# First-trip weight staging: moving the splits of the dense, pair and second-layer weights between the preamble and supertile 0, with the sync-queue loads reordered to match

A Trainium2 kernel in raw Bass, reviewed for correctness before it was run.

## The reference

~~~python
import numpy as np
import jax
import jax.numpy as jnp
def _softmax(x, axis=-1):
    return jax.nn.softmax(x, axis=axis)
def _gelu(x):
    return jax.nn.gelu(x, approximate=True)
def _silu(x):
    return jax.nn.silu(x)
def _sigmoid(x):
    return jax.nn.sigmoid(x)
def _layernorm(x, axis=-1, eps=1e-05):
    m = jnp.mean(x, axis=axis, keepdims=True)
    v = jnp.var(x, axis=axis, keepdims=True)
    return (x - m) / jnp.sqrt(v + eps)
def _scatter_add(tgt, idx, src, axis=0):
    return tgt.at[idx].add(src)
def _segment_sum(src, seg, n):
    return jax.ops.segment_sum(src, seg, n)
kernel_name = 'mk_dlrm_tower_d1_rec_r8_695d39'
def setup_inputs(seed: int=0):
    np.random.seed(seed)
    _w = jnp.asarray
    def _rec_inputs():
        import jax
        import jax.numpy as jnp
        _tk = jax.random.key(seed)
        ids = jnp.stack([jax.random.randint(jax.random.fold_in(_tk, 200 + f), (2048,), 0, v, jnp.int32) for f, v in enumerate([1000, 1250, 1250, 1000, 12500, 125000, 1250, 12500, 1250, 1000, 1250, 12500, 1000, 12500, 12500, 12500, 1000, 12500, 12500, 1000, 1250, 1000, 1000, 1000, 1250, 1000])], axis=1)
        tbl_0 = 0.05 * jax.random.normal(jax.random.fold_in(_tk, 500 + 0), (1000, 128), jnp.float32)
        tbl_1 = 0.05 * jax.random.normal(jax.random.fold_in(_tk, 500 + 1), (1250, 128), jnp.float32)
        tbl_2 = 0.05 * jax.random.normal(jax.random.fold_in(_tk, 500 + 2), (1250, 128), jnp.float32)
        tbl_3 = 0.05 * jax.random.normal(jax.random.fold_in(_tk, 500 + 3), (1000, 128), jnp.float32)
        tbl_4 = 0.05 * jax.random.normal(jax.random.fold_in(_tk, 500 + 4), (12500, 128), jnp.float32)
        tbl_5 = 0.05 * jax.random.normal(jax.random.fold_in(_tk, 500 + 5), (125000, 128), jnp.float32)
        tbl_6 = 0.05 * jax.random.normal(jax.random.fold_in(_tk, 500 + 6), (1250, 128), jnp.float32)
        tbl_7 = 0.05 * jax.random.normal(jax.random.fold_in(_tk, 500 + 7), (12500, 128), jnp.float32)
        tbl_8 = 0.05 * jax.random.normal(jax.random.fold_in(_tk, 500 + 8), (1250, 128), jnp.float32)
        tbl_9 = 0.05 * jax.random.normal(jax.random.fold_in(_tk, 500 + 9), (1000, 128), jnp.float32)
        tbl_10 = 0.05 * jax.random.normal(jax.random.fold_in(_tk, 500 + 10), (1250, 128), jnp.float32)
        tbl_11 = 0.05 * jax.random.normal(jax.random.fold_in(_tk, 500 + 11), (12500, 128), jnp.float32)
        tbl_12 = 0.05 * jax.random.normal(jax.random.fold_in(_tk, 500 + 12), (1000, 128), jnp.float32)
        tbl_13 = 0.05 * jax.random.normal(jax.random.fold_in(_tk, 500 + 13), (12500, 128), jnp.float32)
        tbl_14 = 0.05 * jax.random.normal(jax.random.fold_in(_tk, 500 + 14), (12500, 128), jnp.float32)
        tbl_15 = 0.05 * jax.random.normal(jax.random.fold_in(_tk, 500 + 15), (12500, 128), jnp.float32)
        tbl_16 = 0.05 * jax.random.normal(jax.random.fold_in(_tk, 500 + 16), (1000, 128), jnp.float32)
        tbl_17 = 0.05 * jax.random.normal(jax.random.fold_in(_tk, 500 + 17), (12500, 128), jnp.float32)
        tbl_18 = 0.05 * jax.random.normal(jax.random.fold_in(_tk, 500 + 18), (12500, 128), jnp.float32)
        tbl_19 = 0.05 * jax.random.normal(jax.random.fold_in(_tk, 500 + 19), (1000, 128), jnp.float32)
        tbl_20 = 0.05 * jax.random.normal(jax.random.fold_in(_tk, 500 + 20), (1250, 128), jnp.float32)
        tbl_21 = 0.05 * jax.random.normal(jax.random.fold_in(_tk, 500 + 21), (1000, 128), jnp.float32)
        tbl_22 = 0.05 * jax.random.normal(jax.random.fold_in(_tk, 500 + 22), (1000, 128), jnp.float32)
        tbl_23 = 0.05 * jax.random.normal(jax.random.fold_in(_tk, 500 + 23), (1000, 128), jnp.float32)
        tbl_24 = 0.05 * jax.random.normal(jax.random.fold_in(_tk, 500 + 24), (1250, 128), jnp.float32)
        tbl_25 = 0.05 * jax.random.normal(jax.random.fold_in(_tk, 500 + 25), (1000, 128), jnp.float32)
        _rk = jax.random.fold_in(_tk, 7)
        r_dense_features = -0.000520686 + 1.00062 * jax.random.normal(jax.random.fold_in(_rk, 101), (2048, 128), jnp.float32)
        W_top1 = 0.0405887 * jax.random.normal(jax.random.fold_in(_tk, 801), (607, 512), jnp.float32)
        W_top2 = 0.0441942 * jax.random.normal(jax.random.fold_in(_tk, 802), (512, 256), jnp.float32)
        W_top3 = 0.0625 * jax.random.normal(jax.random.fold_in(_tk, 803), (256, 1), jnp.float32)
        b_top1 = jnp.zeros((512,), jnp.float32)
        b_top2 = jnp.zeros((256,), jnp.float32)
        return (r_dense_features, ids, tbl_0, tbl_1, tbl_2, tbl_3, tbl_4, tbl_5, tbl_6, tbl_7, tbl_8, tbl_9, tbl_10, tbl_11, tbl_12, tbl_13, tbl_14, tbl_15, tbl_16, tbl_17, tbl_18, tbl_19, tbl_20, tbl_21, tbl_22, tbl_23, tbl_24, tbl_25, W_top1, b_top1, W_top2, b_top2, W_top3)
    r_dense_features, ids, tbl_0, tbl_1, tbl_2, tbl_3, tbl_4, tbl_5, tbl_6, tbl_7, tbl_8, tbl_9, tbl_10, tbl_11, tbl_12, tbl_13, tbl_14, tbl_15, tbl_16, tbl_17, tbl_18, tbl_19, tbl_20, tbl_21, tbl_22, tbl_23, tbl_24, tbl_25, W_top1, b_top1, W_top2, b_top2, W_top3 = _rec_inputs()
    def _L0_rec_setup():
        import jax, jax.numpy as jnp
        import numpy as np
        F = 26
        B, D = (2048, 128)
        _IU0, _IU1 = np.triu_indices(F + 1, k=1)
        _IU0 = jnp.asarray(_IU0)
        _IU1 = jnp.asarray(_IU1)
        key = jax.random.key(seed)
        k1, k2 = jax.random.split(key)
        dense_features = jax.random.normal(k1, (B, D), dtype=jnp.float32)
        sparse_features = jax.random.normal(k2, (B, F, D), dtype=jnp.float32)
        return {'dense_features': dense_features, 'sparse_features': sparse_features}
    _L0_rec_all = _L0_rec_setup()
    _L0_rec_in = {k: v for k, v in _L0_rec_all.items() if k in ()}
    del _L0_rec_all
    return {'r_dense_features': r_dense_features, 'ids': ids, 'tbl_0': tbl_0, 'tbl_1': tbl_1, 'tbl_2': tbl_2, 'tbl_3': tbl_3, 'tbl_4': tbl_4, 'tbl_5': tbl_5, 'tbl_6': tbl_6, 'tbl_7': tbl_7, 'tbl_8': tbl_8, 'tbl_9': tbl_9, 'tbl_10': tbl_10, 'tbl_11': tbl_11, 'tbl_12': tbl_12, 'tbl_13': tbl_13, 'tbl_14': tbl_14, 'tbl_15': tbl_15, 'tbl_16': tbl_16, 'tbl_17': tbl_17, 'tbl_18': tbl_18, 'tbl_19': tbl_19, 'tbl_20': tbl_20, 'tbl_21': tbl_21, 'tbl_22': tbl_22, 'tbl_23': tbl_23, 'tbl_24': tbl_24, 'tbl_25': tbl_25, 'W_top1': W_top1, 'b_top1': b_top1, 'W_top2': W_top2, 'b_top2': b_top2, 'W_top3': W_top3}
def reference(r_dense_features, ids, tbl_0, tbl_1, tbl_2, tbl_3, tbl_4, tbl_5, tbl_6, tbl_7, tbl_8, tbl_9, tbl_10, tbl_11, tbl_12, tbl_13, tbl_14, tbl_15, tbl_16, tbl_17, tbl_18, tbl_19, tbl_20, tbl_21, tbl_22, tbl_23, tbl_24, tbl_25, W_top1, b_top1, W_top2, b_top2, W_top3):
    import jax
    import jax.numpy as jnp
    def _L0_rec_ref(dense_features, sparse_features):
        import jax, jax.numpy as jnp
        import numpy as np
        F = 26
        B, D = (2048, 128)
        _IU0, _IU1 = np.triu_indices(F + 1, k=1)
        _IU0 = jnp.asarray(_IU0)
        _IU1 = jnp.asarray(_IU1)
        combined = jnp.concatenate([dense_features[:, None, :], sparse_features], axis=1)
        interactions = jnp.einsum('bfd,bgd->bfg', combined, combined)
        interactions_flat = interactions[:, _IU0, _IU1]
        return jnp.concatenate([dense_features, interactions_flat], axis=1)
    e = jnp.stack([tbl_0[ids[:, 0]], tbl_1[ids[:, 1]], tbl_2[ids[:, 2]], tbl_3[ids[:, 3]], tbl_4[ids[:, 4]], tbl_5[ids[:, 5]], tbl_6[ids[:, 6]], tbl_7[ids[:, 7]], tbl_8[ids[:, 8]], tbl_9[ids[:, 9]], tbl_10[ids[:, 10]], tbl_11[ids[:, 11]], tbl_12[ids[:, 12]], tbl_13[ids[:, 13]], tbl_14[ids[:, 14]], tbl_15[ids[:, 15]], tbl_16[ids[:, 16]], tbl_17[ids[:, 17]], tbl_18[ids[:, 18]], tbl_19[ids[:, 19]], tbl_20[ids[:, 20]], tbl_21[ids[:, 21]], tbl_22[ids[:, 22]], tbl_23[ids[:, 23]], tbl_24[ids[:, 24]], tbl_25[ids[:, 25]]], axis=1)
    z = _L0_rec_ref(r_dense_features, e)
    z = z.reshape(z.shape[0], -1)
    h = jnp.concatenate([z, r_dense_features], axis=1)
    h = jnp.maximum(h @ W_top1 + b_top1, 0.0)
    h = jnp.maximum(h @ W_top2 + b_top2, 0.0)
    y = h @ W_top3
    return y
_drawn_inputs = setup_inputs
def setup_inputs(seed=0):
    import zlib
    import numpy as np
    out = dict(_drawn_inputs(seed))
    spreads = {'b_top1': (0.0, 0.1), 'b_top2': (0.0, 0.1)}
    factors = {}
    for name, (base, spread) in spreads.items():
        noise = np.random.default_rng([zlib.crc32(name.encode()), seed]).standard_normal(out[name].shape)
        drawn = base * np.exp(spread * noise) if base else spread * noise
        out[name] = jnp.asarray(drawn.astype(out[name].dtype))
    for name, factor in factors.items():
        out[name] = (out[name] * factor).astype(out[name].dtype)
    return out
~~~

## The kernel before

This version passed the check below.

~~~python
from contextlib import ExitStack
import concourse.bass as bass
from concourse import mybir
BATCH, FIELDS, DIM = 2048, 26, 128
HOT = [0, 3, 9, 12, 16, 19, 21]
COLD = [f for f in range(FIELDS) if f not in HOT]
HOT_SIZE = 1000
HOT_CHUNKS = 8
HOT_ROWS = HOT_SIZE // HOT_CHUNKS
HOT_BUFFERS = 4
ROWS = FIELDS + 1
PLACES = [0] + [f + 1 for f in COLD] + [f + 1 for f in HOT]
COLD_SLOTS = 1 + len(COLD)
PADDED = 32
PAIRS = ROWS * (ROWS - 1) // 2
PAIR_CHUNKS = 3
CHUNK = PAIRS // PAIR_CHUNKS
SUPER = 256
SUPERS = BATCH // SUPER
HALVES = SUPER // 128
QUADS = 4
STATIONARY = (QUADS - 1) * PADDED + ROWS
GROUPS = SUPER // QUADS
GRAM_CHUNK = 8
GRAM_CHUNKS = GROUPS // GRAM_CHUNK
HALF_CHUNKS = GRAM_CHUNKS // HALVES
HIDDEN1, HIDDEN2 = 512, 256
N1, N2 = HIDDEN1 // 128, HIDDEN2 // 128
COLS_PER_BANK = 8
TURNS = (ROWS - 1 + COLS_PER_BANK - 1) // COLS_PER_BANK
HOT_BANKS = [list(range(k, min(k + 2, len(HOT)))) for k in range(0, len(HOT), 2)]
COLD_BANKS = [list(range(k, min(k + 4, COLD_SLOTS))) for k in range(0, COLD_SLOTS, 4)]
W2_SLOT = 12
N_HOT, N_COLD = len(HOT_BANKS), len(COLD_BANKS)
COLD_TURNS = HALVES * N_COLD
DVE_COLD = COLD_TURNS // 2
ACT_STORES = N_HOT + COLD_TURNS - DVE_COLD
X_BANKS = 2
COLD_PS = [3, 2, 4, 5, 6, 7]
def gathers_of(bank):
    return len([slot for slot in COLD_BANKS[bank] if slot > 0])
def columns_of(turn):
    return [c for c in range(turn * COLS_PER_BANK, (turn + 1) * COLS_PER_BANK) if c < ROWS - 1]
def pair_start(col):
    return col * (ROWS - 1) - col * (col - 1) // 2
def pair_order():
    order = []
    for p in range(ROWS):
        for q in range(p + 1, ROWS):
            low, high = sorted((PLACES[p], PLACES[q]))
            order.append(pair_start(low) + high - low - 1)
    return order
def build(nc, dense, ids, hot_ids, tables, w_dense, w_pairs, w_2, b1, b2, w_3, out):
    f32, f32r, i32 = mybir.dt.float32, mybir.dt.float32r, mybir.dt.int32
    ALU, ACT = mybir.AluOpType, mybir.ActivationFunctionType
    ctx = ExitStack()
    def sb(name, shape, dt=f32):
        return ctx.enter_context(nc.sbuf_tensor(name, shape, dt))
    def sem(name):
        return ctx.enter_context(nc.semaphore(name))
    with ctx:
        ident = sb("ident", [128, 128])
        row_number = sb("row_number", [128, HOT_CHUNKS])
        row_number_int = sb("row_number_int", [128, HOT_CHUNKS], i32)
        index = sb("index", [128, HALVES, len(COLD)], i32)
        cold_rows = sb("cold_rows", [128, HALVES, COLD_SLOTS, DIM])
        hot_index = sb("hot_index", [128, len(HOT), SUPER], i32)
        hot_hi = sb("hot_hi", [HOT_ROWS, len(HOT), HOT_CHUNKS, DIM], f32r)
        hot_lo = sb("hot_lo", [HOT_ROWS, len(HOT), HOT_CHUNKS, DIM], f32r)
        onehot = sb("onehot", [HOT_ROWS, HOT_BUFFERS, HOT_CHUNKS, SUPER], f32r)
        x = sb("x", [DIM, GROUPS, QUADS, PADDED])
        gram = sb("gram", [128, ROWS, GROUPS])
        dense_hi, dense_lo = sb("dense_hi", [DIM, SUPER], f32r), sb("dense_lo", [DIM, SUPER], f32r)
        pairs_hi = sb("pairs_hi", [CHUNK, PAIR_CHUNKS, SUPER], f32r)
        pairs_lo = sb("pairs_lo", [CHUNK, PAIR_CHUNKS, SUPER], f32r)
        hidden = sb("hidden", [128, (N1 + N2) * SUPER])
        h1_hi, h1_lo = sb("h1_hi", [128, N1, SUPER], f32r), sb("h1_lo", [128, N1, SUPER], f32r)
        wd_hi, wd_lo = sb("wd_hi", [DIM, HIDDEN1], f32r), sb("wd_lo", [DIM, HIDDEN1], f32r)
        wp_hi = sb("wp_hi", [CHUNK, PAIR_CHUNKS, HIDDEN1], f32r)
        wp_lo = sb("wp_lo", [CHUNK, PAIR_CHUNKS, HIDDEN1], f32r)
        w2_hi, w2_lo = sb("w2_hi", [128, N1, HIDDEN2], f32r), sb("w2_lo", [128, N1, HIDDEN2], f32r)
        w3_sb = sb("w3_sb", [128, N2])
        bias_1 = sb("bias_1", [128, N1])
        bias_2 = sb("bias_2", [128, N2])
        y = sb("y", [128, BATCH // 128])
        table_size = HOT_CHUNKS * DIM
        staged = x[0:HOT_ROWS].rearrange("p j s r -> p (j s r)").rearrange("p (t n) -> p t n", n=table_size)
        wd_staged = hidden[:, 0:2 * HIDDEN1].rearrange("p (t n) -> p t n", t=2)
        wp_staged = hidden[0:CHUNK, 0:PAIR_CHUNKS * HIDDEN1].rearrange("p (c n) -> p c n", c=PAIR_CHUNKS)
        w2_staged = cold_rows[:, HALVES - 1, W2_SLOT:W2_SLOT + N1 * HIDDEN2 // DIM, :]
        w2_staged = w2_staged.rearrange("p r d -> p (r d)").rearrange("p (c n) -> p c n", c=N1)
        pairs = hidden[0:GROUPS, 0:QUADS * PAIRS].rearrange("j (s k) -> j s k", s=QUADS)
        h1 = hidden[:, 0:N1 * SUPER].rearrange("p (n b) -> p n b", n=N1)
        h2 = hidden[:, N1 * SUPER:(N1 + N2) * SUPER].rearrange("p (n b) -> p n b", n=N2)
        ps = ctx.enter_context(nc.psum_tensor("ps", [128, 8, 512], f32))
        ps_m = ps[:, 2:4, :]
        ps_gram = ps[:, 4:8, :].rearrange("p k (q n) -> p (k q) n", n=128)
        ids_loaded = [sem(f"ids_loaded_{h}") for h in range(HALVES)]
        dense_loaded = [sem(f"dense_loaded_{h}") for h in range(HALVES)]
        hot_ids_loaded = sem("hot_ids_loaded")
        table_loaded = [sem(f"table_loaded_{t}") for t in range(len(HOT))]
        hi_ready, lo_ready = sem("hi_ready"), sem("lo_ready")
        gathered = [[sem(f"gathered_{h}_{b}") for b in range(N_COLD)] for h in range(HALVES)]
        small_weights_loaded = sem("small_weights_loaded")
        weights_staged = [sem(f"weights_staged_{k}") for k in range(3)]
        wd_summed = sem("wd_summed")
        weights_hi, weights_lo = sem("weights_hi"), sem("weights_lo")
        padding_cleared = sem("padding_cleared")
        cleared = sem("cleared")
        ident_ready = sem("ident_ready")
        numbered = sem("numbered")
        row_number_ready = sem("row_number_ready")
        onehot_ready = sem("onehot_ready")
        hot_read = sem("hot_read")
        cold_turned = sem("cold_turned")
        stored_act, stored_dve = sem("stored_act"), sem("stored_dve")
        dense_split = [sem("dense_split_act"), sem("dense_split_dve")]
        gram_ready = sem("gram_ready")
        gram_stored = sem("gram_stored")
        cols_turned = sem("cols_turned")
        cols_stored = [sem("cols_stored_act"), sem("cols_stored_dve")]
        pairs_turned = sem("pairs_turned")
        pairs_split = [sem("pairs_split_act"), sem("pairs_split_dve")]
        l1_ready, l2_ready, l3_ready = sem("l1_ready"), sem("l2_ready"), sem("l3_ready")
        h1_stored = sem("h1_stored")
        h1_split = [sem("h1_split_act"), sem("h1_split_dve")]
        h2_stored = sem("h2_stored")
        y_stored = sem("y_stored")
        y_sent = sem("y_sent")
        def cold_stored(m):
            return m // 2 + 1, (m + 1) // 2
        block = ctx.enter_context(nc.Block())
        @block.sync
        def _(sp):
            def load_ids(h, i):
                sp.dma_start(index[:, h, :], ids[:, h, bass.ds(i, 1), :].rearrange("p o f -> p (o f)")
                             ).then_inc(ids_loaded[h], 16)
            def load_dense(h, i):
                sp.dma_start(cold_rows[:, h, 0, :], dense[:, h, bass.ds(i, 1), :].rearrange("p o d -> p (o d)")
                             ).then_inc(dense_loaded[h], 16)
            def load_hot_ids(i):
                src = hot_ids[bass.ds(i, 1), :].rearrange("o n -> (o n)").partition_broadcast(128)
                sp.dma_start(hot_index[:, :, :].rearrange("p t b -> p (t b)"), src).then_inc(hot_ids_loaded, 16)
            load_ids(0, 0)
            for t in range(len(HOT)):
                sp.dma_start(staged[:, t, :], tables[HOT[t]].rearrange("(p c) d -> p (c d)", c=HOT_CHUNKS)
                             ).then_inc(table_loaded[t], 16)
                if t == 0:
                    load_hot_ids(0)
            load_ids(1, 0)
            load_dense(0, 0)
            load_dense(1, 0)
            for dst, src in ((w3_sb[:, :], w_3), (bias_1[:, :], b1), (bias_2[:, :], b2)):
                sp.dma_start(dst, src).then_inc(small_weights_loaded, 16)
            sp.dma_start(w2_staged, w_2).then_inc(weights_staged[0], 16)
            sp.dma_start(wd_staged, w_dense).then_inc(weights_staged[1], 16)
            sp.wait_ge(weights_lo, 2)
            sp.dma_start(wp_staged, w_pairs).then_inc(weights_staged[2], 16)
            with sp.Fori(0, SUPERS - 1) as i:
                for h in range(HALVES):
                    for b in range(N_COLD):
                        sp.wait_ge(gathered[h][b], (i + 1) * gathers_of(b) * 16)
                    sp.nop(nofuse=True)
                    load_ids(h, i + 1)
                    if h == 0:
                        sp.wait_ge(onehot_ready, (i + 1) * len(HOT))
                        sp.nop(nofuse=True)
                        load_hot_ids(i + 1)
                    sp.wait_ge(cold_turned, i * COLD_TURNS + h * N_COLD + 1)
                    sp.nop(nofuse=True)
                    load_dense(h, i + 1)
            sp.wait_ge(y_stored, SUPERS + 1)
            sp.dma_start(out, y[:, :]).then_inc(y_sent, 16)
            sp.wait_ge(y_sent, 16)
        @block.gpsimd
        def _(pool):
            pool.memset(ident[:, :], 0.0).then_inc(cleared, 1)
            pool.iota(row_number_int[:, :], pattern=[[1, HOT_CHUNKS]], base=0,
                      channel_multiplier=HOT_CHUNKS).then_inc(numbered, 1)
            pool.wait_ge(cleared, 1)
            pool.affine_select(out=ident[:, :], in_=ident[:, :], compare_op=ALU.not_equal, fill=1.0,
                               base=0, pattern=[[-1, 128]], channel_multiplier=1).then_inc(ident_ready, 1)
            def gather(i, first):
                for h in range(HALVES):
                    pool.wait_ge(ids_loaded[h], (i + 1) * 16)
                    pool.nop(nofuse=True)
                    for b in range(N_COLD):
                        if first and h == HALVES - 1 and b == W2_SLOT // 4:
                            pool.wait_ge(weights_lo, 1)
                            pool.nop(nofuse=True)
                        if not first:
                            pool.wait_ge(cold_turned, i * COLD_TURNS + (h * N_COLD + b + 1 - COLD_TURNS))
                            pool.nop(nofuse=True)
                        for slot in COLD_BANKS[b]:
                            if slot > 0:
                                pool.indirect_dma_start(
                                    cold_rows[:, h, slot, :], None, tables[COLD[slot - 1]],
                                    bass.IndirectOffsetOnAxis(ap=index[:, h, slot - 1:slot], axis=0),
                                ).then_inc(gathered[h][b], 16)
            gather(0, True)
            with pool.Fori(1, SUPERS) as i:
                gather(i, False)
        def cold_store(m):
            h, b = divmod(m, N_COLD)
            slots = COLD_BANKS[b]
            src = ps[:, COLD_PS[b], 0:len(slots) * 128].rearrange("d (r b) -> d r b", b=128)
            js = slice(h * GROUPS // HALVES, (h + 1) * GROUPS // HALVES)
            return x[:, js, :, slots[0]:slots[-1] + 1].rearrange("d j s r -> d r (j s)"), src
        def hot_store(a):
            n, first = len(HOT_BANKS[a]), COLD_SLOTS + HOT_BANKS[a][0]
            src = ps[:, a % X_BANKS, 0:n * SUPER].rearrange("d (r b) -> d r b", b=SUPER)
            return x[:, :, :, first:first + n].rearrange("d j s r -> d r (j s)"), src
        def gram_copy(c, s):
            at = (c % 2) * GRAM_CHUNK
            src = ps_gram[PADDED * s:PADDED * s + ROWS, at:at + GRAM_CHUNK, s * ROWS:(s + 1) * ROWS]
            dst = gram[PADDED * s:PADDED * s + ROWS, :, c * GRAM_CHUNK:(c + 1) * GRAM_CHUNK]
            return dst.rearrange("g f j -> g j f"), src
        def store_columns(engine, copy, i, t, odd):
            engine.wait_ge(cols_turned, i * TURNS + t + 1)
            for k, f in enumerate(columns_of(t)):
                if k % 2 == odd:
                    n = ROWS - 1 - f
                    at = odd * GROUPS
                    src = ps_m[at:at + GROUPS, t % 2, (k // 2) * 128:(k // 2 + 1) * 128]
                    src = src.rearrange("j (s g) -> j s g", s=QUADS)
                    done = copy(pairs[:, :, pair_start(f):pair_start(f) + n], src[:, :, f + 1:ROWS])
            return done
        dense_x = x[:, :, :, 0:1].rearrange("d j s r -> d (j s r)")
        def turned_pairs(part, dst):
            chunks = [0, 1] if part == 0 else [2]
            src = ps_m[0:CHUNK, part, 0:len(chunks) * SUPER].rearrange("p (c s j) -> p c s j", c=len(chunks), s=QUADS)
            return dst[:, chunks[0]:chunks[-1] + 1, :].rearrange("p c (j s) -> p c s j", s=QUADS), src
        weights = ((w2_staged, w2_hi, w2_lo), (wd_staged[:, 0, :], wd_hi, wd_lo), (wp_staged, wp_hi, wp_lo))
        @block.scalar
        def _(act):
            def store_hot(i, a):
                act.wait_ge(hot_read, i * len(HOT) + min(2 * a + 2, len(HOT)))
                act.activation(*hot_store(a), ACT.Copy).then_inc(stored_act, 1)
            def copy(dst, src):
                return act.activation(dst, src, ACT.Copy)
            def supertile(i, first, last):
                def hot(a):
                    if not last:
                        store_hot(i + 1, a)
                for h in range(HALVES):
                    for m in range(h * N_COLD, (h + 1) * N_COLD):
                        if m % 2 == 0:
                            act.wait_ge(cold_turned, i * COLD_TURNS + m + 1)
                            act.activation(*cold_store(m), ACT.Copy).then_inc(stored_act, 1)
                    if first and h == 0:
                        split_high(1)
                    if h == HALVES - 1:
                        own, others = cold_stored(h * N_COLD)
                        act.wait_ge(stored_act, i * ACT_STORES + N_HOT + own)
                        act.wait_ge(stored_dve, i * DVE_COLD + others)
                        act.activation(dense_hi[:, :], dense_x, ACT.Copy).then_inc(dense_split[0], 1)
                    for c in range(h * HALF_CHUNKS, (h + 1) * HALF_CHUNKS):
                        act.wait_ge(gram_ready, i * GRAM_CHUNKS + c + 1)
                        for s in range(QUADS):
                            done = act.activation(*gram_copy(c, s), ACT.Copy)
                        done.then_inc(gram_stored, 1)
                    if first and h == 0:
                        split_high(2)
                hot(0)
                for t in range(TURNS):
                    store_columns(act, copy, i, t, 1).then_inc(cols_stored[0], 1)
                hot(1)
                for part in range(2):
                    act.wait_ge(pairs_turned, i * 2 + part + 1)
                    act.activation(*turned_pairs(part, pairs_hi), ACT.Copy).then_inc(pairs_split[0], 1)
                for n in range(N1):
                    if n % 2 == 0:
                        act.wait_ge(l1_ready, i * 2 + n // 2 + 1)
                    act.activation(h1_hi[:, n, :], ps_m[:, n // 2, (n % 2) * SUPER:(n % 2 + 1) * SUPER],
                                   ACT.Relu, bias=bias_1[:, n:n + 1]).then_inc(h1_split[0], 1)
                for m in range(N2):
                    act.wait_ge(l2_ready, i * 2 + m + 1)
                    done = act.activation(h2[:, m, :], ps_m[:, m, 0:SUPER], ACT.Relu, bias=bias_2[:, m:m + 1])
                done.then_inc(h2_stored, 1)
                hot(2)
                act.wait_ge(l3_ready, i + 1)
                act.activation(y[:, bass.ds(i * HALVES, HALVES)], ps_m[:, 0, 0:HALVES],
                               ACT.Copy).then_inc(y_stored, 1)
                hot(3)
            def split_high(k):
                staged_w, hi, _ = weights[k]
                if k == 1:
                    act.wait_ge(wd_summed, 1)
                else:
                    act.wait_ge(weights_staged[k], 16)
                act.activation(hi[:], staged_w, ACT.Copy).then_inc(weights_hi, 1)
            act.memzero(y[:, :]).then_inc(y_stored, 1)
            for t in range(len(HOT)):
                act.wait_ge(table_loaded[t], 16)
                act.activation(hot_hi[:, t].rearrange("p c d -> p (c d)"), staged[:, t, :],
                               ACT.Copy).then_inc(hi_ready, 1)
            split_high(0)
            act.wait_ge(lo_ready, len(HOT))
            act.memzero(x[:, :, :, ROWS:PADDED]).then_inc(padding_cleared, 1)
            for a in range(N_HOT):
                store_hot(0, a)
            act.wait_ge(small_weights_loaded, 3 * 16)
            supertile(0, True, False)
            with act.Fori(1, SUPERS - 1) as i:
                supertile(i, False, False)
            supertile(SUPERS - 1, False, True)
        @block.vector
        def _(dve):
            def split_low(t):
                dve.wait_ge(hi_ready, t + 1)
                dve.tensor_tensor(hot_lo[:, t].rearrange("p c d -> p (c d)"), staged[:, t, :],
                                  hot_hi[:, t].rearrange("p c d -> p (c d)").bitcast(f32),
                                  ALU.subtract).then_inc(lo_ready, 1)
            def split_low_weights(k):
                staged_w, hi, lo = weights[k]
                dve.wait_ge(weights_hi, k + 1)
                dve.tensor_tensor(lo[:], staged_w, hi[:].bitcast(f32), ALU.subtract).then_inc(weights_lo, 1)
            def make_onehot(i, t, first):
                if t >= HOT_BUFFERS:
                    dve.wait_ge(hot_read, i * len(HOT) + t - HOT_BUFFERS + 1)
                elif not first:
                    last_user = max(u for u in range(len(HOT)) if u % HOT_BUFFERS == t)
                    dve.wait_ge(hot_read, (i - 1) * len(HOT) + last_user + 1)
                for c in range(HOT_CHUNKS):
                    done = dve.tensor_scalar(onehot[:, t % HOT_BUFFERS, c, :], hot_index[0:HOT_ROWS, t, :],
                                             row_number[0:HOT_ROWS, c:c + 1], None, ALU.is_equal)
                done.then_inc(onehot_ready, 1)
            def supertile(i, first, last):
                def onehots(*ts):
                    if not last:
                        for t in ts:
                            make_onehot(i + 1, t, False)
                def next_ids():
                    if not last:
                        dve.wait_ge(hot_ids_loaded, (i + 2) * 16)
                if not first:
                    next_ids()
                    onehots(0)
                for h in range(HALVES):
                    for m in range(h * N_COLD, (h + 1) * N_COLD):
                        if m % 2:
                            dve.wait_ge(cold_turned, i * COLD_TURNS + m + 1)
                            dve.tensor_copy(*cold_store(m)).then_inc(stored_dve, 1)
                    if first and h == 0:
                        dve.wait_ge(weights_staged[1], 16)
                        dve.tensor_tensor(wd_staged[:, 0, :], wd_staged[:, 0, :], wd_staged[:, 1, :],
                                          ALU.add).then_inc(wd_summed, 1)
                        split_low_weights(0)
                        split_low_weights(1)
                        next_ids()
                        onehots(0, 1, 2)
                        split_low_weights(2)
                        onehots(3)
                    elif h == 0:
                        onehots(1, 2, 3)
                dve.wait_ge(dense_split[0], i + 1)
                dve.tensor_tensor(dense_lo[:, :], dense_x, dense_hi[:, :].bitcast(f32),
                                  ALU.subtract).then_inc(dense_split[1], 1)
                onehots(4, 5)
                for t in range(TURNS):
                    store_columns(dve, dve.tensor_copy, i, t, 0).then_inc(cols_stored[1], 1)
                for part in range(2):
                    dve.wait_ge(pairs_split[0], i * 2 + part + 1)
                    chunks = slice(0, 2) if part == 0 else slice(2, 3)
                    for c in range(PAIR_CHUNKS)[chunks]:
                        at = (c % 2) * SUPER
                        src = ps_m[0:CHUNK, part, at:at + SUPER].rearrange("p (s j) -> p s j", s=QUADS)
                        hi, lo = (v[:, c, :].rearrange("p (j s) -> p s j", s=QUADS) for v in (pairs_hi, pairs_lo))
                        done = dve.tensor_tensor(lo, src, hi.bitcast(f32), ALU.subtract)
                    done.then_inc(pairs_split[1], 1)
                onehots(*range(6, len(HOT)))
                for n in range(N1):
                    if n % 2 == 0:
                        dve.wait_ge(h1_split[0], i * N1 + n + 2)
                    done = dve.tensor_scalar(h1[:, n, :], ps_m[:, n // 2, (n % 2) * SUPER:(n % 2 + 1) * SUPER],
                                             bias_1[:, n:n + 1], 0.0, ALU.add, ALU.max)
                    if n % 2:
                        done.then_inc(h1_stored, 1)
                        dve.wait_ge(h1_stored, i * 2 + n // 2 + 1)
                        dve.tensor_tensor(h1_lo[:, n - 1:n + 1, :], h1[:, n - 1:n + 1, :],
                                          h1_hi[:, n - 1:n + 1, :].bitcast(f32),
                                          ALU.subtract).then_inc(h1_split[1], 1)
            dve.memset(gram[:, :, :], 0.0).then_inc(padding_cleared, 1)
            dve.wait_ge(numbered, 1)
            dve.tensor_copy(row_number[:, :], row_number_int[:, :]).then_inc(row_number_ready, 1)
            dve.wait_ge(row_number_ready, 1)
            for t in range(len(HOT)):
                split_low(t)
                if t == 0:
                    dve.wait_ge(hot_ids_loaded, 16)
                if t < HOT_BUFFERS:
                    make_onehot(0, t, True)
            for t in range(HOT_BUFFERS, len(HOT)):
                make_onehot(0, t, True)
            dve.wait_ge(small_weights_loaded, 3 * 16)
            supertile(0, True, False)
            with dve.Fori(1, SUPERS - 1) as i:
                supertile(i, False, False)
            supertile(SUPERS - 1, False, True)
        @block.tensor
        def _(pe):
            def read_hot(i, t, first):
                if t % 2 == 0:
                    if t // 2 >= X_BANKS:
                        pe.wait_ge(stored_act, i * ACT_STORES + t // 2 - X_BANKS + 1)
                    elif not first:
                        last_user = max(a for a in range(N_HOT) if a % X_BANKS == t // 2)
                        pe.wait_ge(stored_act, (i - 1) * ACT_STORES + last_user + 1)
                if first:
                    pe.wait_ge(lo_ready, t + 1)
                pe.wait_ge(onehot_ready, i * len(HOT) + t + 1)
                o = ps[:, (t // 2) % X_BANKS, (t % 2) * SUPER:(t % 2 + 1) * SUPER]
                for c in range(HOT_CHUNKS):
                    for part in (hot_hi, hot_lo):
                        done = pe.matmul(o, part[:, t, c, :], onehot[:, t % HOT_BUFFERS, c, :],
                                         start=c == 0 and part is hot_hi,
                                         stop=c == HOT_CHUNKS - 1 and part is hot_lo)
                done.then_inc(hot_read, 1)
            def split_products(o, terms, lo_split, lo_count):
                products = [(w, z) for w_hi, w_lo, z, _ in terms for w, z in ((w_hi, z), (w_lo, z))]
                products += [(w_hi, z_lo) for w_hi, _, _, z_lo in terms]
                for k, (w, z) in enumerate(products):
                    if k == 2 * len(terms) and lo_split is not None:
                        pe.wait_ge(lo_split, lo_count)
                    done = pe.matmul(o, w, z, start=k == 0, stop=k == len(products) - 1)
                return done
            def supertile(i, first, last):
                def hot(*ts):
                    if not last:
                        for t in ts:
                            read_hot(i + 1, t, False)
                for h in range(HALVES):
                    for b in range(N_COLD):
                        if h == 0 and COLD_PS[b] == 2:
                            pe.wait_ge(y_stored, i + 1)
                        if h > 0 and COLD_PS[b] in (4, 6):
                            pe.wait_ge(gram_stored, i * GRAM_CHUNKS + h * HALF_CHUNKS - (COLD_PS[b] == 4))
                        if b == 0:
                            pe.wait_ge(dense_loaded[h], (i + 1) * 16)
                        pe.wait_ge(gathered[h][b], (i + 1) * gathers_of(b) * 16)
                        for k, slot in enumerate(COLD_BANKS[b]):
                            done = pe.transpose(ps[:, COLD_PS[b], k * 128:(k + 1) * 128], cold_rows[:, h, slot, :],
                                                ident[:, :])
                        done.then_inc(cold_turned, 1)
                    if not (first and h == 0):
                        hot(h)
                    act_count, dve_count = cold_stored((h + 1) * N_COLD - 1)
                    pe.wait_ge(stored_act, i * ACT_STORES + N_HOT + act_count)
                    pe.wait_ge(stored_dve, i * DVE_COLD + dve_count)
                    for c in range(h * HALF_CHUNKS, (h + 1) * HALF_CHUNKS):
                        if c % HALF_CHUNKS >= 2:
                            pe.wait_ge(gram_stored, i * GRAM_CHUNKS + c - 1)
                        for q in range(GRAM_CHUNK):
                            j = c * GRAM_CHUNK + q
                            done = pe.matmul(ps_gram[0:STATIONARY, (c % 2) * GRAM_CHUNK + q, 0:QUADS * ROWS],
                                             x[:, j, :, :].rearrange("d s r -> d (s r)")[:, 0:STATIONARY],
                                             x[:, j, :, 0:ROWS], start=True, stop=True)
                        done.then_inc(gram_ready, 1)
                    if first and h == 0:
                        hot(0)
                hot(2)
                pe.wait_ge(gram_stored, (i + 1) * GRAM_CHUNKS)
                for t in range(TURNS):
                    if t >= 2:
                        pe.wait_ge(cols_stored[0], i * TURNS + t - 1)
                        pe.wait_ge(cols_stored[1], i * TURNS + t - 1)
                    else:
                        pe.nop(nofuse=True)
                    for k, f in enumerate(columns_of(t)[::2]):
                        done = pe.transpose(ps_m[:, t % 2, k * 128:(k + 1) * 128],
                                            gram[:, f:f + 2, :].rearrange("q f j -> q (f j)"), ident[:, :])
                    done.then_inc(cols_turned, 1)
                    if t == 1:
                        hot(3)
                pe.wait_ge(cols_stored[0], (i + 1) * TURNS)
                pe.wait_ge(cols_stored[1], (i + 1) * TURNS)
                pe.nop(nofuse=True)
                for c in range(PAIR_CHUNKS):
                    for s in range(QUADS):
                        at = (c % 2) * SUPER + s * GROUPS
                        done = pe.transpose(ps_m[0:CHUNK, c // 2, at:at + GROUPS],
                                            pairs[:, s, c * CHUNK:(c + 1) * CHUNK], ident[0:GROUPS, 0:GROUPS])
                    if c >= 1:
                        done.then_inc(pairs_turned, 1)
                hot(4)
                pe.wait_ge(weights_lo, len(weights))
                pe.wait_ge(dense_split[1], i + 1)
                pe.wait_ge(pairs_split[0], (i + 1) * 2)
                pe.wait_ge(pairs_split[1], (i + 1) * 2)
                for n in range(N1):
                    w = slice(n * 128, (n + 1) * 128)
                    terms = [(wd_hi[:, w], wd_lo[:, w], dense_hi[:, :], dense_lo[:, :])]
                    terms += [(wp_hi[:, c, w], wp_lo[:, c, w], pairs_hi[:, c, :], pairs_lo[:, c, :])
                              for c in range(PAIR_CHUNKS)]
                    done = split_products(ps_m[:, n // 2, (n % 2) * SUPER:(n % 2 + 1) * SUPER], terms, None, None)
                    if n % 2:
                        done.then_inc(l1_ready, 1)
                hot(5)
                pe.wait_ge(h1_split[0], (i + 1) * N1)
                pe.wait_ge(h1_stored, i * 2 + 1)
                for m in range(N2):
                    if m == 1:
                        pe.wait_ge(h1_stored, (i + 1) * 2)
                    w = slice(m * 128, (m + 1) * 128)
                    done = split_products(ps_m[:, m, 0:SUPER], [
                        (w2_hi[:, n, w], w2_lo[:, n, w], h1_hi[:, n, :], h1_lo[:, n, :]) for n in range(N1)],
                        h1_split[1] if m == 0 else None, (i + 1) * 2)
                    done.then_inc(l2_ready, 1)
                hot(*range(6, len(HOT)))
                pe.wait_ge(h2_stored, i + 1)
                for half in range(HALVES):
                    for m in range(N2):
                        done = pe.matmul(ps_m[:, 0, half:half + 1], h2[:, m, half * 128:(half + 1) * 128],
                                         w3_sb[:, m:m + 1], start=m == 0, stop=m == N2 - 1)
                done.then_inc(l3_ready, 1)
            for t in range(len(HOT)):
                read_hot(0, t, True)
            pe.wait_ge(ident_ready, 1)
            pe.wait_ge(padding_cleared, 2)
            supertile(0, True, False)
            with pe.Fori(1, SUPERS - 1) as i:
                supertile(i, False, False)
            supertile(SUPERS - 1, False, True)
def kernel(**inputs):
    import numpy as np
    import concourse.bacc as bacc
    from concourse.bass_utils import run_bass_kernel_spmd
    nc = bacc.Bacc("TRN2", target_bir_lowering=False, num_devices=1)
    arrays = {}
    def given(name, array):
        a = np.ascontiguousarray(array)
        arrays[name] = a
        return nc.dram_tensor(name, a.shape, mybir.dt.from_np(a.dtype), kind="ExternalInput").ap()
    def on_partitions(array, p):
        a = np.asarray(array)
        return a.reshape(-1, p, a.shape[-1]).transpose(1, 0, 2)
    all_ids = np.asarray(inputs["ids"])
    dense = given("dense_dram", np.asarray(inputs["r_dense_features"])
                  .reshape(SUPERS, HALVES, 128, DIM).transpose(2, 1, 0, 3))
    ids = given("ids_dram", all_ids[:, COLD].reshape(SUPERS, HALVES, 128, len(COLD)).transpose(2, 1, 0, 3))
    hot_ids = given("hot_ids_dram", all_ids[:, HOT].reshape(SUPERS, SUPER, len(HOT))
                    .transpose(0, 2, 1).reshape(SUPERS, -1))
    tables = [given(f"tbl_{f}_dram", inputs[f"tbl_{f}"]) for f in range(FIELDS)]
    w1 = np.asarray(inputs["W_top1"])
    w_dense = given("w_dense_dram", on_partitions(np.concatenate([w1[:DIM], w1[DIM + PAIRS:]]), DIM))
    w_pairs = given("w_pairs_dram", on_partitions(w1[DIM:DIM + PAIRS][pair_order()], CHUNK))
    w_2 = given("w_2_dram", on_partitions(inputs["W_top2"], 128))
    w_3 = given("w_3_dram", np.asarray(inputs["W_top3"]).reshape(N2, 128).T)
    b1 = given("b1_dram", np.asarray(inputs["b_top1"]).reshape(N1, 128).T)
    b2 = given("b2_dram", np.asarray(inputs["b_top2"]).reshape(N2, 128).T)
    out = nc.dram_tensor("y_dram", (128, BATCH // 128), mybir.dt.float32, kind="ExternalOutput").ap()
    build(nc, dense, ids, hot_ids, tables, w_dense, w_pairs, w_2, b1, b2, w_3, out)
    result = run_bass_kernel_spmd(nc, [arrays], core_ids=[0])
    return result.results[0]["y_dram"].T.reshape(BATCH, 1)
~~~

## The change

The change shortens the first supertile by moving one-time weight work to places where engines are otherwise waiting. The dense-weight sum, the high split of `w_dense` and the low splits of `w_2` and `w_dense` go into the preamble, beside the one-hot building. The pair-weight load is issued inside a peeled first trip of the sync engine's loop, after the next ids and hot ids. Its low split moves behind the dense split on the vector engine, so that supertile 0's cold-row copies are not held up.

~~~diff
--- before.py
+++ after.py
@@ -153,11 +153,9 @@
             for dst, src in ((w3_sb[:, :], w_3), (bias_1[:, :], b1), (bias_2[:, :], b2)):
                 sp.dma_start(dst, src).then_inc(small_weights_loaded, 16)
             sp.dma_start(w2_staged, w_2).then_inc(weights_staged[0], 16)
             sp.dma_start(wd_staged, w_dense).then_inc(weights_staged[1], 16)
-            sp.wait_ge(weights_lo, 2)
-            sp.dma_start(wp_staged, w_pairs).then_inc(weights_staged[2], 16)
-            with sp.Fori(0, SUPERS - 1) as i:
+            def load_next(i, first):
                 for h in range(HALVES):
                     for b in range(N_COLD):
                         sp.wait_ge(gathered[h][b], (i + 1) * gathers_of(b) * 16)
                     sp.nop(nofuse=True)
@@ -165,11 +163,17 @@
                     if h == 0:
                         sp.wait_ge(onehot_ready, (i + 1) * len(HOT))
                         sp.nop(nofuse=True)
                         load_hot_ids(i + 1)
+                    if first and h == 0:
+                        sp.wait_ge(weights_lo, 2)
+                        sp.dma_start(wp_staged, w_pairs).then_inc(weights_staged[2], 16)
                     sp.wait_ge(cold_turned, i * COLD_TURNS + h * N_COLD + 1)
                     sp.nop(nofuse=True)
                     load_dense(h, i + 1)
+            load_next(0, True)
+            with sp.Fori(1, SUPERS - 1) as i:
+                load_next(i, False)
             sp.wait_ge(y_stored, SUPERS + 1)
             sp.dma_start(out, y[:, :]).then_inc(y_sent, 16)
             sp.wait_ge(y_sent, 16)
         @block.gpsimd
@@ -246,10 +250,8 @@
                     for m in range(h * N_COLD, (h + 1) * N_COLD):
                         if m % 2 == 0:
                             act.wait_ge(cold_turned, i * COLD_TURNS + m + 1)
                             act.activation(*cold_store(m), ACT.Copy).then_inc(stored_act, 1)
-                    if first and h == 0:
-                        split_high(1)
                     if h == HALVES - 1:
                         own, others = cold_stored(h * N_COLD)
                         act.wait_ge(stored_act, i * ACT_STORES + N_HOT + own)
                         act.wait_ge(stored_dve, i * DVE_COLD + others)
@@ -296,8 +298,9 @@
                                ACT.Copy).then_inc(hi_ready, 1)
             split_high(0)
             act.wait_ge(lo_ready, len(HOT))
             act.memzero(x[:, :, :, ROWS:PADDED]).then_inc(padding_cleared, 1)
+            split_high(1)
             for a in range(N_HOT):
                 store_hot(0, a)
             act.wait_ge(small_weights_loaded, 3 * 16)
             supertile(0, True, False)
@@ -341,22 +344,18 @@
                         if m % 2:
                             dve.wait_ge(cold_turned, i * COLD_TURNS + m + 1)
                             dve.tensor_copy(*cold_store(m)).then_inc(stored_dve, 1)
                     if first and h == 0:
-                        dve.wait_ge(weights_staged[1], 16)
-                        dve.tensor_tensor(wd_staged[:, 0, :], wd_staged[:, 0, :], wd_staged[:, 1, :],
-                                          ALU.add).then_inc(wd_summed, 1)
-                        split_low_weights(0)
-                        split_low_weights(1)
                         next_ids()
                         onehots(0, 1, 2)
-                        split_low_weights(2)
-                        onehots(3)
                     elif h == 0:
                         onehots(1, 2, 3)
                 dve.wait_ge(dense_split[0], i + 1)
                 dve.tensor_tensor(dense_lo[:, :], dense_x, dense_hi[:, :].bitcast(f32),
                                   ALU.subtract).then_inc(dense_split[1], 1)
+                if first:
+                    split_low_weights(2)
+                    onehots(3)
                 onehots(4, 5)
                 for t in range(TURNS):
                     store_columns(dve, dve.tensor_copy, i, t, 0).then_inc(cols_stored[1], 1)
                 for part in range(2):
@@ -389,10 +388,15 @@
                 if t == 0:
                     dve.wait_ge(hot_ids_loaded, 16)
                 if t < HOT_BUFFERS:
                     make_onehot(0, t, True)
+            dve.wait_ge(weights_staged[1], 16)
+            dve.tensor_tensor(wd_staged[:, 0, :], wd_staged[:, 0, :], wd_staged[:, 1, :],
+                              ALU.add).then_inc(wd_summed, 1)
             for t in range(HOT_BUFFERS, len(HOT)):
                 make_onehot(0, t, True)
+            split_low_weights(0)
+            split_low_weights(1)
             dve.wait_ge(small_weights_loaded, 3 * 16)
             supertile(0, True, False)
             with dve.Fori(1, SUPERS - 1) as i:
                 supertile(i, False, False)
~~~

## The check

The check is the build for the chip, then a run in the instruction-level simulator with its race detector on. The run must end, and the outputs must be finite and agree with the reference within bounds. The ways it can end:

A. it passes
B. a data race: two accesses to the same memory (SBUF, PSUM or DRAM) that nothing orders, a PSUM bank conflict among them
C. a semaphore race: a wait that different increments can meet, or an increment or clear that is not ordered with a wait and can change what the wait sees
D. deadlock or hang: instructions wait on each other for ever, whether the build finds the cycle, the simulator stops, or the run times out
E. NaN or inf turns up in an output or on the way
F. wrong values: finite, but they differ from the reference by more than the check allows
G. a read of memory that was never written or still holds another tile's data, or an access out of bounds
H. the build refuses the kernel: no space, an operand or instruction that the hardware rules do not allow, or a check of the builder such as low-precision accumulation
I. the chip stops the program with an error

## The review, before the run

**Preamble deadlock: none found.** ACT now runs `split_high(1)` before `store_hot(0, a)`, so it waits for `wd_summed`.
- DVE raises `wd_summed` before `make_onehot(0, 4..6)`. It needs only `weights_staged[1]`, which SP issues with no wait in front.
- The one-hots 4, 5 and 6 need `hot_read` >= 1, 2 and 3. PE meets those without any `stored_act`; only `read_hot(0, 4)` onward needs it.
- `split_low_weights(0)` and `(1)` need `weights_hi` 1 and 2. ACT gives the first before its wait for `lo_ready` 7 and the second after it, and DVE has already reached `lo_ready` 7.

**SP peel: safe.** `load_next(0, True)` waits for half 0's gathers, `onehot_ready` 7 and `weights_lo` 2, all reachable. `next_ids()` needs `hot_ids_loaded` 32, issued before the `weights_lo` wait. The trips are 0 plus 1..6, the same seven as before.

**`w2_staged` in `cold_rows[:, 1, 12:20]`: safe.** Pool waits for `weights_lo` 1 before half 1, bank 3.

**`wd_staged` overwritten by the `wp_staged` DMA: safe.** `weights_lo` 2 follows ACT's read through `weights_hi` 2, and follows DVE's own reads.

**One-hot order: safe.** Trip 1 still builds 0, 1, 2, 3, 4, 5, 6. PE's `hot(2)` needs `onehot_ready` 10 and `hot(3)` needs 11. Buffer 3 is free at `hot_read` 4.

**`hidden`: the least trusted place.** `wp_staged` is `hidden[0:117, 0:1536]` and `pairs` is `hidden[0:64, 0:1404]`, so they are the same bytes. DVE reads `wp_staged` in `split_low_weights(2)`. ACT writes `pairs` in `store_columns(act, copy, i, t, 1)`.

In the old version the split stood in half 0, before DVE's cold store m=5. ACT waits in half 1 for `stored_dve` >= 3, which counts m=1, 3 and 5, so the read came before every ACT column store.

Now the split stands after `dense_lo`, behind all five DVE cold stores. The order ACT's turn-0 write depends on is this:
- `store_columns` waits for `cols_turned` >= 1.
- PE raises that after `gram_stored` 8, an ACT count, and after `hot(2)`, which needs `onehot_ready` 10. DVE reached 10 with `onehots(0, 1, 2)` in half 0, before the moved split.
- PE's half-1 gram waits for `stored_dve` 5, which is m=9 and also before the split.
- ACT's `hot(0)` waits for `hot_read` 9, which needs one-hots 0 and 1 of trip 1 only.

The first signals DVE sends after the read are `weights_lo` 3, `onehot_ready` 11 and up, and `cols_stored[1]`. PE waits for `onehot_ready` 11 in `hot(3)`, after it has raised `cols_turned` 2. It waits for `cols_stored[1]` first at turn 2, and for `weights_lo` 3 only before layer 1.

So ACT's stores of turns 0 and 1 (columns 1, 3, 5, 7, then 9, 11, 13, 15) have no order against DVE's read of `wp_staged`. Column 1 alone writes `pairs[:, :, 26:51]`, inside the region being read. DVE's own column stores follow its split in program order. ACT's `split_high(2)` is ordered before ACT's writes: PE raises `cols_turned` only after `gram_stored` 8, which ACT raises after that split.

In practice the split probably finishes while PE does the second half's grams and `hot(2)`, so values may come out right. A detector that follows semaphores would still report the pair. A wait on `weights_lo` 3 in ACT before its first-trip column stores would close it.

**Numerics, shapes, PSUM:** operands, arithmetic and banks are unchanged. `wd_hi`, `wd_lo` and `w2_lo` are written earlier than before, and PE still waits for `weights_lo` 3.

Chances: A 9%, B 84%, C 2%, D 2%, E 0.5%, F 1%, G 0.5%, H 0.5%, I 0.5%.
Forecast: B

## The result

The version failed with a data race.

~~~text
RaceCondition: Single-core race (core 0)
WRITE(hidden) without proper synchronization with prior op READ(hidden) which is DVE instruction #99, but this WRITE is only synchronized with DVE instructions through #97.
Prior Instruction I-975 : DVE TensorTensor wait:S[weights_hi]>=3 out=[dt.float32r@wp_lo_set:[[1536, 117], [1, 1536]]] in=[dt.float32@hidden_set:[[1536, 117], [1, 1536]], dt.float32@wp_hi_set:[[1536, 117], [1, 1536]]] op=AluOpType.subtract  update:S[weights_lo]++1
Current Instruction I-1004 : DVE TensorCopy wait:S[cols_turned]>=1 out=[dt.float32@hidden_set:[[1536, 64], [351, 4], [1, 26]]] in=[dt.float32@ps_set+1025:[[4096, 64], [32, 4], [1, 26]]] 
~~~

## The repair

A later version passed the same check. Against the failing version:

~~~diff
--- before.py
+++ after.py
@@ -264,6 +264,8 @@
                     if first and h == 0:
                         split_high(2)
                 hot(0)
+                if first:
+                    act.wait_ge(weights_lo, len(weights))
                 for t in range(TURNS):
                     store_columns(act, copy, i, t, 1).then_inc(cols_stored[0], 1)
                 hot(1)
@@ -356,6 +358,8 @@
                     split_low_weights(2)
                     onehots(3)
                 onehots(4, 5)
+                if first:
+                    dve.wait_ge(weights_lo, len(weights))
                 for t in range(TURNS):
                     store_columns(dve, dve.tensor_copy, i, t, 0).then_inc(cols_stored[1], 1)
                 for part in range(2):
~~~

## Which parts matter

Each of these was run through the same check:

- only the part of the repair at lines 267 to 267 (from `for t in range(TURNS):`) of the failing version: failed with a data race, as before
- only the part of the repair at lines 359 to 359 (from `for t in range(TURNS):`) of the failing version: failed with a data race, as before

## Why

**The shared bytes.** Two views of `hidden` overlap. `wp_staged` is `hidden[0:CHUNK, 0:PAIR_CHUNKS * HIDDEN1]`, which is 117 partitions by 1536 elements. `pairs` is `hidden[0:GROUPS, 0:QUADS * PAIRS]`, which is 64 partitions by 1404 elements. In the first trip DVE reads `wp_staged` in `split_low_weights(2)`, and `store_columns` then writes `pairs` from both DVE and ACT.

**What the move removed.** Before the change, the split stood in half 0, ahead of DVE's cold stores m=5, 7 and 9. PE waits for `stored_dve` 5 (m=9) before the half-1 grams, so `cols_turned` 1 implied that the split was over. ACT's half-1 wait for `stored_dve` 3 implied it as well. The change put the split after `dense_lo`, behind every cold store.

**The message, counted out.** Number the DVE instructions from 1.
- 1 to 41: the memset, the `row_number` copy, seven `split_low` and the four 8-instruction one-hots 0 to 3.
- 42: the dense-weight sum.
- 43 to 66: one-hots 4 to 6.
- 67 and 68: weight splits 0 and 1.
- 69 and 70: cold stores m=1 and 3.
- 71 to 94: trip 1's one-hots 0 to 2.
- 95 to 97: m=5, 7 and 9.
- 98: `dense_lo`.
- 99: `split_low_weights(2)`.

The reported write is the column-0 copy, `[[1536, 64], [351, 4], [1, 26]]`, which waits for `cols_turned` 1. The latest DVE work PE has waited for by then is `stored_dve` 5, which is #97. The read is #99. This matches the tool's "only synchronized with DVE instructions through #97". The one-hots between the split and the copy wait only on `hot_read`, which PE raises without waiting for #99. Program order on DVE did not count for the detector here.

**The second pair.** ACT's turn-0 stores also wait only for `cols_turned` 1, and nothing else ACT waits on by then comes from #99 or later. Turn 1 is the same: PE raises `cols_turned` 2 before `hot(3)` waits for `onehot_ready` 11. From turn 2 PE waits for `cols_stored[1]`, which follows the split.

**The repair.** #99 itself raises `weights_lo` to 3. The wait `act.wait_ge(weights_lo, len(weights))` orders ACT's column stores after it, and `dve.wait_ge(weights_lo, len(weights))` does the same for DVE's. Each alone still failed with a data race, and the two together pass, so both are needed. The ACT wait alone leaves the reported DVE pair open. The DVE wait alone does not reach ACT's turns 0 and 1. The repair has no other lines.

The ACT wait is a cure, because no dependency held those accesses apart before. The DVE wait adds a completion order to two instructions that already issue in order, with 24 one-hot instructions between them.

**Not settled.** The messages of the two partial runs are not shown, so that the DVE-only run failed on the ACT pair is read from the code. Whether ACT would ever overtake the split in time is not shown either.

## On a chip

By the code, ACT's stores could do harm: if one landed before DVE's read, `wp_lo` would be built, at the overwritten places, from pair values instead of weights and would spoil layer 1 for every supertile; no run shows that timing. The DVE pair named in the message is probably harmless: the Trainium skill's page "VectorE: DVE Perf Modes" reports stale same-engine read-after-write, gone with one intervening DVE op, and here a write follows a read with 24 ops between, a case the page does not measure.

## The review in hindsight

The forecast was right, and so was the region. The deciding step was listing which DVE signals come first after the moved read (`weights_lo` 3, `onehot_ready` 11, `cols_stored[1]`) and finding that PE waits for none of them before it raises `cols_turned` 1 and 2.

One step went wrong: "DVE's own column stores follow its split in program order." It assumed that issue order on one engine is enough. That DVE pair is the one the tool reported, and the argument already made for ACT applied to it unchanged: `cols_turned` 1 covers DVE only as far as the m=9 store. The kernel itself does not rely on DVE program order for two read-after-write pairs. DVE waits for `row_number_ready` after its own copy, and for `h1_stored` after its own `tensor_scalar`.

As a result the proposed fix, "A wait on `weights_lo` 3 in ACT before its first-trip column stores would close it," covers half of the fault. The run with only that wait failed with a data race.

## What to carry to other kernels

When a compute instruction moves later on its engine, find every later write to the bytes it reads, through all views of the buffer, and check that each writer waits, directly or through other engines, on a signal raised by the moved instruction's completion or ordered after that completion, or, on the same engine, that an explicit drain stands between the two. Signals raised between the old place and the new one, such as a store count, no longer cover it. Include writers on the same engine: this race detector did not accept DVE program order alone, and of this repair's two waits neither was enough without the other.
